# A change to a kernel

A Trainium2 kernel in raw Bass. Each change is traced through the code before it is run; then its result is given, and at the end why.

## The inputs

From the reference program:

~~~python
kernel_name = 'mk_xattn_ffn_d2_seqx_r8_df4a0a'
~~~

The reference program's inputs, by name, type and shape:

~~~text
x: float32 [64, 64, 128]
ctx_768: float32 [64, 64, 96]
mask_BxS_bf1: bool [64, 64]
mask_BxS2_bf1: bool [64, 64]
L0_xattn_Wq: float32 [128, 128]
L0_xattn_Wk: float32 [96, 128]
L0_xattn_Wv: float32 [96, 128]
L0_xattn_W_film_in: float32 [128, 256]
L0_xattn_b_film_in: float32 [256]
L0_xattn_W_film_out: float32 [128, 256]
L0_xattn_b_film_out: float32 [256]
L0_xattn_g_norm_in: float32 [128]
L0_xattn_b_norm_in: float32 [128]
L0_xattn_g_norm_out: float32 [128]
L0_xattn_b_norm_out: float32 [128]
L0_xattn_g_ffn: float32 [128]
L0_xattn_b_ffn: float32 [128]
L0_xattn_W1: float32 [128, 512]
L0_xattn_b1: float32 [512]
L0_xattn_W2: float32 [512, 128]
L0_xattn_b2: float32 [128]
L0_xattn_log_dt: float32 [128]
L0_xattn_A_re: float32 [128, 64]
L0_xattn_A_im: float32 [128, 64]
L0_xattn_C_re: float32 [128, 64]
L0_xattn_C_im: float32 [128, 64]
L0_xattn_D_skip: float32 [128]
L0_xattn_mod_gate: float32 []
L0_ffn_rw1: float32 [128, 512]
L0_ffn_rb1: float32 [512]
L0_ffn_rw2: float32 [512, 8]
L0_ffn_rb2: float32 [8]
L0_ffn_ew1: float32 [8, 128, 512]
L0_ffn_eb1: float32 [8, 512]
L0_ffn_ew2: float32 [8, 512, 128]
L0_ffn_eb2: float32 [8, 128]
L1_xattn_Wq: float32 [128, 128]
L1_xattn_bq: float32 [128]
L1_xattn_Wk: float32 [96, 128]
L1_xattn_bk: float32 [128]
L1_xattn_Wv: float32 [96, 128]
L1_xattn_bv: float32 [128]
L1_xattn_Wo: float32 [128, 128]
L1_xattn_bo: float32 [128]
L1_xattn_scale: float32 [1]
L1_ffn_Wg: float32 [8, 128]
L1_ffn_W1: float32 [8, 256, 128]
L1_ffn_b1: float32 [8, 256]
L1_ffn_A1: float32 [8, 16, 128]
L1_ffn_B1: float32 [8, 256, 16]
L1_ffn_W2: float32 [8, 128, 256]
L1_ffn_b2: float32 [8, 128]
L1_ffn_A2: float32 [8, 16, 256]
L1_ffn_B2: float32 [8, 128, 16]
L1_ffn_W3: float32 [8, 256, 128]
L1_ffn_b3: float32 [8, 256]
L1_ffn_A3: float32 [8, 16, 128]
L1_ffn_B3: float32 [8, 256, 16]
~~~

## The kernel

This version passes the check below. Parts that the changes do not touch are left out, as marked.

~~~python
from contextlib import ExitStack
import numpy as np
import concourse.bass as bass
from concourse import mybir
F32 = mybir.dt.float32
U8 = mybir.dt.uint8
I32 = mybir.dt.int32
U32 = mybir.dt.uint32
F32R = mybir.dt.float32r
ALU = mybir.AluOpType
ACT = mybir.ActivationFunctionType
AX = mybir.AxisListType
P = 128
B, T, D = 64, 64, 128
DC = 96
NT = B * T // P
TB = 4
# ... lines 18 to 22 left out
HID = 512
NE = 8
CAP = 512
HE = 256
# ... lines 27 to 33 stand in the diff
TWO_PI = 2.0 * np.pi
ROUND = float(1.5 * 2 ** 23)
VEC = {}
# ... lines 37 to 42 left out
class Steps:
    def __init__(self, eng, sem):
        self.eng, self.sem, self.n = eng, sem, 0
# ... lines 46 to 57 left out
    def clear(self):
        self.wait()
        self.eng.sem_clear(self.sem)
        self.n = 0
class Marks:
    def __init__(self, eng, sem):
        self.eng, self.sem, self.n = eng, sem, 0
# ... lines 65 to 70 left out
class Chip:
    def __init__(self, nc, ctx):
        self.nc, self.ctx = nc, ctx
        self.own, self.before = [], []
    def sb(self, name, shape, dt=F32, ctx=None):
        return (ctx or self.ctx).enter_context(self.nc.sbuf_tensor(name, shape, dt))
    def ps(self, name, shape, ctx, dt=F32):
        return ctx.enter_context(self.nc.psum_tensor(name, shape, dt))
    def sem(self, name):
        self.own.append(self.nc.alloc_semaphore(name=name))
        return self.own[-1]
# ... lines 82 to 86 left out
        self.own, self.before = [], self.own
class Tile:
    def __init__(self, t, k, j, fixed):
        self.t, self.k, self.j, self.fixed = t, k, j, fixed
# ... lines 91 to 106 left out
def after(eng, sem, n):
    if not isinstance(n, int) or n > 0:
        eng.wait_ge(sem, n)
def wide(ap, shape):
    return ap.to_broadcast(shape)
def block_statistics(dve, step, src, w):
    for k in range(TB):
        step.did(dve.bn_stats(w["st"][:, k, :], src[:, k, :]))
# ... lines 115 to 118 left out
def inverse_root(pool, step, w, done):
    v, r = w["v"][:], w["rstd"][:]
    step.then(pool.tensor_scalar(v, w["mv"][:, :, 1], EPS, None, ALU.add))
    n = v.shape[1]
    pool.tensor_tensor(r, v, w["half"][:, 0:n], ALU.pow).then_inc(done, 1)
def normalise_block(dve, out, src, w):
# ... lines 125 to 130 stand in the diff
        mk8 = C.sb("mk8", [P, NT, T], U8, ctx)
        tm8 = C.sb("tm8", [NT, P], U8, ctx)
        tmf = C.sb("tmf", [NT, P], ctx=ctx)
# ... lines 134 to 143 left out
        st = C.sb("st", [P, NT, 6], ctx=ctx)
        w = {n: C.sb("w_" + n, [P, NT] + k, ctx=ctx) for n, k in (("mv", [2]), ("v", []), ("a", []), ("rstd", []))}
        shift = C.sb("shift", [P, NT], ctx=ctx)
        w2 = {"mv": C.sb("w_mv2", [P, NT, 2], ctx=ctx), "v": C.sb("w_v2", [P, NT], ctx=ctx), "a": w["a"], "rstd": G.rstd2, "half": G.half}
        w["half"] = G.half
        psv = C.ps("psv", [P, 512], ctx)
        pst = C.ps("pst", [P, 512], ctx)
        psw = C.ps("psw", [P, 512], ctx)
        s = {n: C.sem("setup_" + n) for n in (
            "kin", "vec", "masks", "film", "rest", "zero", "ident", "vec_ps", "vec_sb",
# ... lines 154 to 161 stand in the diff
                xv = A["x"].rearrange("(n b) t d -> (b t) n d", b=2)
                for k in range(4):
                    sp.dma_start(G.X[:, 8 * k:8 * k + 8, :], xv[:, 8 * k:8 * k + 8, :]).then_inc(x_loaded[k], 16)
                for k, name in enumerate(("L0_xattn_W_film_in", "L0_xattn_W_film_out")):
                    sp.dma_start(film0[:, 256 * k:256 * k + 256], A[name]).then_inc(s["film"], 16)
                for k, name in enumerate(("L0_xattn_b_film_in", "L0_xattn_b_film_out")):
# ... lines 168 to 172 left out
                for b2 in range(2):
                    src = bass.AP(m.tensor, b2 * T, [[0, T], [2 * T, NT], [1, T]])
                    sp.dma_start(mk8[T * b2:T * b2 + T, :, :], src).then_inc(s["masks"], 16)
# ... lines 176 to 179 left out
                for dst, src in loads:
                    sp.dma_start(dst, src).then_inc(s["rest"], 16)
                fold.sync(sp)
# ... lines 183 to 187 left out
            def _(pool):
                pool.memset(G.ident[:], 0.0).then_inc(s["zero"], 1)
                pool.memset(G.triu[:], 1.0).then_inc(s["zero"], 1)
                pool.memset(G.ones[:], 1.0).then_inc(s["zero"], 1)
                pool.memset(G.onesrow[:], 1.0).then_inc(s["zero"], 1)
                pool.wait_ge(s["zero"], 4)
                pool.affine_select(out=G.ident[:], in_=G.ident[:], compare_op=ALU.not_equal, fill=1.0,
# ... lines 195 to 200 stand in the diff
                pool.memset(G.half[:], -0.5).then_inc(s["ident"], 1)
                step = Steps(pool, s["step"])
                pool.wait_ge(s["var"], 1)
# ... lines 204 to 207 left out
                var2 = w2["mv"][:, :, 1]
                step.then(pool.tensor_tensor(var2, w["rstd"][:], w["rstd"][:], ALU.mult))
                step.then(pool.tensor_tensor(var2, var2, w["mv"][:, :, 1], ALU.mult))
                inverse_root(pool, step, w2, s["root"])
# ... lines 212 to 223 left out
                pool.wait_ge(s["pool"], 4)
            @block.tensor
            def _(pe):
# ... lines 227 to 243 stand in the diff
            @block.scalar
            def _(act):
                act.dma_start(kin[:, 0, :], A["L0_xattn_A_re"]).then_inc(s["kin"], 16)
# ... lines 247 to 249 left out
                for name, (at, n) in VEC.items():
                    src = A[name]
                    if len(src.shape) == 1:
                        src = src.rearrange("(c p) -> c p", p=D)
                    else:
                        src = src.rearrange("e (c p) -> (e c) p", p=D)
                    act.dma_start(vrow[at:at + n, :], src).then_inc(s["vec"], 16)
                act.preload_act_table(ACT.Exp)
                act.wait_ge(s["vec_ps"], 1)
                act.activation(G.vec[:], psv[:, 0:NVEC], ACT.Copy).then_inc(s["vec_sb"], 1)
                act.wait_ge(s["vec_sb"], 1)
                at = VEC["L0_xattn_log_dt"][0]
                act.activation(G.dt[:], G.vec[:, at:at + 1], ACT.Exp).then_inc(s["exp"], 1)
                act.wait_ge(s["args"], 1)
# ... lines 264 to 285 stand in the diff
            def _(dve):
                step = Steps(dve, s["dve"])
                for k in range(4):
# ... lines 289 to 297 left out
                dve.wait_ge(s["exp"], 1)
# ... lines 299 to 312 left out
                dve.wait_ge(s["exp"], 2)
# ... lines 314 to 358 left out
                dve.wait_ge(s["ident"], 11)
# ... lines 360 to 367 left out
def first_attention(nc, C, A, G):
    scale = 1.0 / float(np.sqrt(DH0).astype(np.float32))
    with ExitStack() as ctx:
# ... lines 371 to 377 left out
        rs, at, abd = two("rs", [P, 2, H0]), two("at", [P, P]), two("abd", [P, P])
# ... lines 379 to 388 left out
        loaded = [C.sem(f"att0_ctx_loaded{j}") for j in range(2)]
        again = [C.sem(f"att0_ctx_again{j}") for j in range(2)]
        ctx_v = A["ctx_768"].rearrange("b t d -> (b t) d")
        with nc.Block() as block:
            @block.sync
            def _(sp):
                def rows(t):
                    return ctx_v[bass.ds(t * P, P), :]
                def slot(x):
                    a, c = x.by(3), x.by(-1)
                    if a.real():
                        after(sp, s["turned"], a.t - 1)
                        sp.dma_start(cs[a.j][:], rows(a.t)).then_inc(loaded[a.j], 16)
# ... lines 402 to 410 left out
            def _(pool):
                step = Steps(pool, s["pool"])
                for j in range(2):
                    for m in (kb[j], abd[j], at[j]):
                        pool.memset(m[:], 0.0).then_inc(s["zero"], 1)
                    pool.memset(us[j][:], 1.0).then_inc(s["zero"], 1)
# ... lines 417 to 443 left out
            def _(pe):
                pe.wait_ge(s["zero"], 8)
                def slot(x):
                    turn, qk, score, attn, vec, film = (x.by(d) for d in (3, 2, 1, -1, -2, -3))
                    if turn.real():
# ... lines 449 to 451 left out
                        pe.wait_ge(loaded[j], (turn.k + 1) * 16)
                        pe.transpose(psa[j][0:DC, P:2 * P], cs[j][:], G.ident[:]).then_inc(s["turned"], 1)
# ... lines 454 to 476 left out
                    if attn.real():
                        pe.wait_ge(s["attn"], attn.t + 1)
                        after(pe, s["u_sb"], attn.t - 1)
                        pe.transpose(psb[attn.j][:, 0:P], at[attn.j][:], G.ident[:]).then_inc(s["attn_turned"], 1)
                march(slot, -3, NT + 3)
            @block.scalar
            def _(act):
                act.preload_act_table(ACT.Exp)
                copy = lambda out, in_: act.activation(out, in_, ACT.Copy)
                def slot(x):
                    turn, qk, attn, vec, film = (x.by(d) for d in (3, 2, -1, -2, -3))
                    if turn.real():
                        j = turn.j
                        act.wait_ge(s["turned"], turn.t + 1)
# ... lines 491 to 496 left out
                    if x.real():
                        act.wait_ge(s["diff"], x.t + 1)
                        act.activation(ee[x.j][:], dd[x.j][:], ACT.Exp, scale=scale).then_inc(s["exp"], 1)
# ... lines 500 to 520 left out
            def _(dve):
                dve.wait_ge(s["zero"], 8)
# ... lines 523 to 542 left out
                def slot(x):
                    t, j, p = x.t, x.j, x.by(-1)
                    if p.real():
                        dve.wait_ge(s["exp"], p.t + 1)
# ... lines 547 to 563 left out
                    if x.real():
                        done = [replace(x, 0, sc[j], h, found) for h in range(2)]
# ... lines 566 to 569 left out
                    if x.real():
                        done += [replace(x, 0, sc[j], h, found) for h in range(2, H0)]
                        for r in range(1, KTOP // 8):
                            found = top(x, r, wk_[j], done)
                            done = [replace(x, r, wk_[j], h, found) for h in range(H0)]
                        last[t] = done[-1]
                march(slot, 0, NT + 1)
def toeplitz(G, sp, row, done):
    src = bass.AP(G.kd.tensor, T - row, [[0, 2], [P, D], [1, T]])
    whole = G.toe[:]
    pitch = whole.ap[0][0]
    dst = bass.AP(whole.tensor, whole.offset + row * pitch, [[T * pitch, 2], [T, D], [1, T]])
    sp.dma_start(dst, src).then_inc(done, 16)
def convolution(nc, C, A, G):
    CH = 16
    NG = D // CH
    with ExitStack() as ctx:
        psy = [C.ps(f"psy{j}", [P, CH, NT], ctx) for j in range(4)]
# ... lines 588 to 590 left out
        with nc.Block() as block:
# ... lines 592 to 599 left out
            def _(pe):
                for g in range(NG):
                    after(pe, s["y_film"], g - 3)
                    for c in range(CH):
                        for b2 in range(2):
                            rows = slice(T * b2, T * b2 + T)
                            mm = pe.matmul(psy[g % 4][rows, c, :], G.toe[rows, g * CH + c, :], G.XM[rows, :, g * CH + c],
# ... lines 607 to 609 left out
            def _(dve):
                for g in range(NG + 1):
                    if g < NG:
                        dve.wait_ge(s["y"], g + 1)
                        after(dve, s["y_shift"], g - 1)
                        dve.tensor_tensor(ym[g % 2][:], psy[g % 4][:].rearrange("p c b -> p b c"),
                                          G.FO[:, :, g * CH:g * CH + CH], ALU.mult).then_inc(s["y_film"], 1)
                    if g > 0:
                        q = g - 1
                        dve.wait_ge(s["y_film"], q + 1)
# ... lines 620 to 704 stand in the diff
        xs = [C.sb(f"comb_xs{j}", [P, TB, D], ctx=ctx) for j in range(2)]
        ln = [{n: C.sb(f"comb_{n}{j}", [P, TB] + k, ctx=ctx) for n, k in (("st", [6]), ("mv", [2]), ("v", []), ("rstd", []))} | {"half": G.half}
              for j in range(2)]
        pst = [C.ps(f"comb_pst{j}", [P, TB * P], ctx) for j in range(2)]
# ... lines 709 to 713 left out
        with nc.Block() as block:
# ... lines 715 to 755 left out
            def _(act):
                for b in range(NBLK):
                    act.wait_ge(s["turned"], b + 1)
                    act.activation(G.XF[:, b * TB * P:(b + 1) * TB * P], pst[b % 2][:], ACT.Copy).then_inc(s["turned_sb"], 1)
def turn_rows(nc, C, G, tag):
    with ExitStack() as ctx:
        xs = [C.sb(f"{tag}xs{j}", [P, TB, D], ctx=ctx) for j in range(2)]
        full = {n: C.sb(tag + n, [P, NT] + k, ctx=ctx) for n, k in (("st", [6]), ("mv", [2]), ("v", []), ("rstd", []))}
        def part(b, n=1):
            return {k: m[:, b * TB:(b + n) * TB] for k, m in full.items()} | {"half": G.half}
        HALF = NBLK // 2
        pst = [C.ps(f"{tag}pst{j}", [P, TB * P], ctx) for j in range(2)]
        s = {n: C.sem(tag + n) for n in ("var", "root", "xs", "turned", "turned_sb", "dve", "pool")}
        with nc.Block() as block:
# ... lines 770 to 776 left out
            def _(dve):
                step = Steps(dve, s["dve"])
                for b in range(NBLK):
                    block_statistics(dve, step, G.X[:, b * TB:(b + 1) * TB, :], part(b)).then_inc(s["var"], 1)
                for b in range(NBLK):
                    dve.wait_ge(s["root"], b // HALF + 1)
                    after(dve, s["turned"], b - 1)
                    normalise_block(dve, xs[b % 2], G.X[:, b * TB:(b + 1) * TB, :], part(b)).then_inc(s["xs"], 1)
            @block.tensor
            def _(pe):
                for b in range(NBLK):
                    pe.wait_ge(s["xs"], b + 1)
                    after(pe, s["turned_sb"], b - 1)
                    for k in range(TB):
                        mm = pe.transpose(pst[b % 2][:, k * P:(k + 1) * P], xs[b % 2][:, k, :], G.ident[:])
                    mm.then_inc(s["turned"], 1)
            @block.scalar
            def _(act):
                act.preload_act_table(ACT.Copy)
                for b in range(NBLK):
                    act.wait_ge(s["turned"], b + 1)
                    act.activation(G.XF[:, b * TB * P:(b + 1) * TB * P], pst[b % 2][:], ACT.Copy).then_inc(s["turned_sb"], 1)
# ... lines 799 to 820 left out
def routing_memory(C, ctx, tag, G):
    idx = C.sb(tag + "idx", [P, NT], ctx=ctx)
    w = {"m": C.sb(tag + "m", [P, 2, NT], ctx=ctx), "e": C.sb(tag + "e", [P, NT, NE], ctx=ctx),
         "idx": [idx[:], idx[:]], "d": C.sb(tag + "d", [P, NT], ctx=ctx),
# ... lines 825 to 831 stand in the diff
    with ExitStack() as ctx:
        def two(name, shape):
            return [C.sb(f"{name}{j}", shape, ctx=ctx) for j in range(2)]
        w1, rw1 = C.sb("w1", [D, HID], ctx=ctx), C.sb("rw1", [D, HID], ctx=ctx)
        w2, rw2 = C.sb("w2", [P, NH, D], ctx=ctx), C.sb("rw2", [P, NH, 32], ctx=ctx)
# ... lines 837 to 845 left out
        sel = C.sb("rt_sel", [P, NT, NE], ctx=ctx)
# ... lines 847 to 849 left out
        spare = C.sb("rt_spare", [P, 2, NT], ctx=ctx)
        empty = C.sb("rt_empty", [P, NE * CAP // P, ROW], ctx=ctx)
# ... lines 852 to 854 left out
        pst = C.ps("mlp_pst", [P, TB * P], ctx)
        psh = [C.ps(f"mlp_psh{c}", [P, TB * P], ctx) for c in range(NH)]
        psy = [C.ps(f"mlp_psy{j}", [P, TB, D], ctx) for j in range(2)]
        psg = C.ps("rt_psg", [P, TB * P], ctx)
# ... lines 859 to 865 stand in the diff
            return 0 <= t < NBLK
        with nc.Block() as block:
            @block.sync
            def _(sp):
                sp.wait_ge(s["padded"], 1)
                for dst, src in ((w1[:], A["L0_xattn_W1"]), (w2[:], A["L0_xattn_W2"].rearrange("(c p) d -> p c d", p=P)),
# ... lines 872 to 876 left out
                    sp.dma_start(dst, src).then_inc(s["weights"], 16)
                sp.wait_ge(s["zeros"], 1)
                sp.wait_ge(s["empty"], 1)
                sp.dma_start(G.slots_in[0:NE * CAP, :].rearrange("(p r) d -> p r d", p=P), empty[:]).then_inc(s["cleared"], 16)
                for k in range(2):
# ... lines 882 to 891 stand in the diff
                step = Steps(pool, s["pool"])
                step.then(pool.tensor_tensor(pick[:], G.ident[:, 0:NE], G.ident[:, 32:32 + NE], ALU.add))
                for c in range(2, NH):
                    step.then(pool.tensor_tensor(pick[:], pick[:], G.ident[:, 32 * c:32 * c + NE], ALU.add))
                pool.sem_inc(s["pick"], 1)
                pool.iota(empty_i[:], pattern=[[1, NE * CAP // P]], base=-NE * CAP, channel_multiplier=NE * CAP // P).then_inc(s["spare"], 1)
                pool.iota(spare_i[:], pattern=[[P * NT, 2], [1, NT]], base=NE * CAP, channel_multiplier=NT).then_inc(s["spare"], 1)
                pool.memset(empty[:], 0.0).then_inc(s["zeros"], 1)
                clear(pool)
# ... lines 901 to 912 left out
            def _(pe):
                pe.wait_ge(s["weights"], 8 * 16)
                for t in range(-1, NBLK + 3):
                    if blk(t + 1):
# ... lines 917 to 920 left out
                        for k in range(TB):
                            mm = pe.transpose(pst[:, k * P:(k + 1) * P], xs[j][:, k, :], G.ident[:])
                        mm.then_inc(s["turned"], 1)
                    if blk(t):
                        pe.wait_ge(s["xf"], t + 1)
                        for c in range(NH):
                            after(pe, r_sb[c], t - 2)
                            pe.matmul(psh[c][:], w1[:, c * P:(c + 1) * P], xf[t % 2][:], start=True, stop=True).then_inc(h_ps[c], 1)
# ... lines 929 to 962 left out
                pe.wait_ge(s["sel"], 1)
                pe.matmul(psl[:, 1, :, :], G.triu[:], sel[:], start=True, stop=False)
                pe.matmul(psl[:, 1, :, :], G.ones[:], run[1][:], start=False, stop=True).then_inc(s["pos"], 1)
            @block.scalar
            def _(act):
                act.preload_act_table(ACT.Gelu)
                for t in range(-1, NBLK + 3):
# ... lines 970 to 977 left out
                    if blk(t - 3):
                        b = t - 3
                        act.wait_ge(s["logits"], b + 1)
                        act.activation(lgt[:, b * TB:(b + 1) * TB, :].rearrange("p k t -> p (k t)"), psg[:], ACT.Copy).then_inc(s["logits_sb"], 1)
                    if blk(t - 2):
                        b = t - 2
                        act.wait_ge(s["turned1"], b + 1)
                        act.activation(xf1[b % 2][:], pst[:], ACT.Identity).then_inc(s["xf1"], 1)
# ... lines 986 to 989 left out
                act.activation(w["d"][:], w["d"][:], ACT.Exp).then_inc(s["exp"], 1)
            @block.vector
            def _(dve):
                step = Steps(dve, s["dve"])
                dve.wait_ge(s["spare"], 2)
                step.did(dve.tensor_copy(spare[:], spare_i[:]))
                step.did(dve.tensor_copy(G.row[:, :, HOME], spare_i[:, 0, :]))
                dve.wait_ge(s["zeros"], 1)
                dve.tensor_copy(empty[:, :, HOME], empty_i[:]).then_inc(s["empty"], 1)
                dve.wait_ge(s["weights"], 8 * 16)
                for t in range(-2, NBLK + 2):
# ... lines 1001 to 1010 left out
                    if blk(close):
# ... lines 1012 to 1014 left out
                        dve.tensor_tensor(xt, xt, psy[close % 2][:], ALU.add).then_inc(s["y_taken"], 1)
# ... lines 1016 to 1036 left out
                src, k = 0, 1
                while k < NT:
                    dve.tensor_copy(run[1 - src][:, 0:k, :], run[src][:, 0:k, :])
                    step.then(dve.tensor_tensor(run[1 - src][:, k:NT, :], run[src][:, k:NT, :], run[src][:, 0:NT - k, :], ALU.add))
                    src, k = 1 - src, 2 * k
                assert src == 1
                dve.sem_inc(s["sel"], 1)
                dve.wait_ge(s["exp"], 1)
                weigh(dve, step, w)
                dve.wait_ge(s["pos"], 1)
# ... lines 1047 to 1049 left out
                step.then(dve.tensor_tensor(sel[:], psl[:, 1, :, :], wide(base[:].unsqueeze(1), [P, NT, NE]), ALU.add))
                slot, keep = w["m"][:, 0, :], w["m"][:, 1, :]
                for k in range(2):
                    oh = w["oh"][k]
                    step.then(dve.tensor_tensor(lg[:], oh[:], sel[:], ALU.mult))
# ... lines 1055 to 1059 left out
                    step.then(dve.tensor_tensor(keep, spare[:, k, :], keep, ALU.mult))
                    step.then(dve.tensor_tensor(keep, spare[:, k, :], keep, ALU.subtract))
                    step.then(dve.tensor_tensor(slot, slot, keep, ALU.add))
                    step.then(dve.tensor_copy(G.slot_in[:, k, :], slot))
def prepare_biases(C, A, tag, name, ctx):
    gs = C.sb(tag + "gs", [P, NBLK, TB, 32], ctx=ctx)
    bd = C.sb(tag + "bd", [P, TB, D], ctx=ctx)
    zero, loaded = C.sem(tag + "zero"), C.sem(tag + "loaded")
    def clear(pool):
        pool.memset(bd[:], 0.0).then_inc(zero, 1)
        pool.memset(gs[:], 0.0).then_inc(zero, 1)
    def load(sp):
        sp.wait_ge(zero, 2)
        for k in range(TB):
# ... lines 1074 to 1088 stand in the diff
                def _(pool):
                    beside(pool)
            @block.tensor
            def _(pe):
                pe.wait_ge(s["gs"], 1)
                for half in range(2):
                    for k in range(NBLK // 2):
                        b = half * (NBLK // 2) + k
                        mm = pe.transpose(pst[half][:, k, :], gs[:, b, :, :].rearrange("p k e -> p (k e)"), G.ident[:])
                    mm.then_inc(s["turned"], 1)
                for b in range(NBLK):
# ... lines 1100 to 1114 stand in the diff
                for b in range(NBLK):
                    dve.wait_ge(s["y"], b + 1)
                    rows = G.X[:, b * TB:(b + 1) * TB, :]
                    dve.tensor_tensor(rows, rows, psy[b % len(psy)][:], ALU.add).then_inc(s["x"], 1)
def send_rows(C, G):
    sent = C.sem("rows_sent")
    def send(pool):
        for t in range(NT):
            for k in range(2):
                pool.indirect_dma_start(G.slots_in, bass.IndirectOffsetOnAxis(ap=G.slot_in[:, k, t:t + 1], axis=0),
                                        G.row[:, t, :], None).then_inc(sent, 16)
        pool.wait_ge(sent, 2 * NT * 16)
    return send
def first_experts(nc, C, A, G):
    eb1 = VEC["L0_ffn_eb1"][0]
    S = CAP // P
    with ExitStack() as ctx:
        w1 = [C.sb(f"ew1{j}", [D, HID], ctx=ctx) for j in range(2)]
        w2 = [C.sb(f"ew2{j}", [P, 4, D], ctx=ctx) for j in range(2)]
# ... lines 1134 to 1141 left out
        psh = [C.ps(f"ex_psh{c}", [P, CAP], ctx) for c in range(4)]
        pst = C.ps("ex_pst", [P, CAP], ctx)
        psy = [C.ps(f"ex_psy{j}", [P, S, D], ctx) for j in range(2)]
# ... lines 1145 to 1147 left out
        loaded = [C.sem(f"ex_weights{j}") for j in range(2)]
# ... lines 1149 to 1151 left out
        with nc.Block() as block:
            @block.sync
            def _(sp):
                for e in range(NE):
# ... lines 1156 to 1160 left out
                    sp.dma_start(w1[j][:], A["L0_ffn_ew1"][e]).then_inc(loaded[j], 16)
                    sp.dma_start(w2[j][:], A["L0_ffn_ew2"][e].rearrange("(c p) d -> p c d", p=P)).then_inc(loaded[j], 16)
# ... lines 1163 to 1174 left out
            def _(pe):
                def turn(e):
                    pe.wait_ge(rows[e % 2], (e // 2 + 1) * 16)
                    after(pe, s["turned_sb"], e)
                    for k in range(S):
                        mm = pe.transpose(pst[:, k * P:(k + 1) * P], xr[e % 2][:, k, 0:D], G.ident[:])
                    mm.then_inc(s["turned"], 1)
                turn(0)
                for e in range(NE):
                    j = e % 2
                    pe.wait_ge(loaded[j], (e // 2 + 1) * 32)
                    pe.wait_ge(s["turned_sb"], e + 1)
                    for c in range(4):
                        after(pe, h_sb[c], e)
                        pe.matmul(psh[c][:], w1[j][:, c * P:(c + 1) * P], xt[j][:], start=True, stop=True).then_inc(h_ps[c], 1)
# ... lines 1190 to 1208 left out
            def _(dve):
# ... lines 1210 to 1230 left out
                for e in range(NE):
                    dve.wait_ge(s["turned"], e + 1)
                    dve.tensor_copy(xt[e % 2][:], pst[:]).then_inc(s["turned_sb"], 1)
# ... lines 1234 to 1237 left out
def second_attention(nc, C, A, G):
# ... lines 1239 to 1241 left out
    with ExitStack() as ctx:
# ... lines 1243 to 1255 left out
        sm, ri, rc, rt, of = two("sm", [P, H1]), two("ri", [P, H1]), two("rc", [P, H1, DH1]), two("rt", [P, P]), two("of", [P, P])
# ... lines 1257 to 1267 left out
        with nc.Block() as block:
            @block.sync
            def _(sp):
                for dst, name in ((wq, "Wq"), (wk, "Wk"), (wv, "Wv"), (wo, "Wo")):
                    sp.dma_start(dst[:], A["L1_xattn_" + name]).then_inc(s["weights"], 16)
# ... lines 1273 to 1275 left out
            def _(pool):
# ... lines 1277 to 1284 left out
                pool.sem_inc(s["zero"], 1)
                for j in range(2):
                    step.then(pool.memset(vb[j][:], 0.0))
                pool.sem_inc(s["zero"], 1)
# ... lines 1289 to 1378 left out
            def _(act):
# ... lines 1380 to 1382 left out
                ident = ACT.Identity
                def exp(g, half):
# ... lines 1385 to 1446 left out
                        dve.tensor_reduce(sm[x.j][:], pp[x.j][:], AX.X, ALU.add).then_inc(s["sums"], 1)
# ... lines 1448 to 1451 left out
                        dve.tensor_tensor(of[c.j][:], pso[:, 0:P], rt[c.j][:], ALU.mult).then_inc(s["of"], 1)
# ... lines 1453 to 1462 left out
def second_router(nc, C, A, G, clear, load):
    with ExitStack() as ctx:
# ... lines 1465 to 1471 left out
        with nc.Block() as block:
# ... lines 1473 to 1480 left out
            def _(pe):
                pe.wait_ge(s["wg"], 16)
                pe.transpose(psw[:], wg[:], G.ident[0:NE, 0:NE]).then_inc(s["wg_ps"], 1)
# ... lines 1484 to 1488 left out
            def _(act):
                act.preload_act_table(ACT.Exp)
                act.wait_ge(s["wg_ps"], 1)
                act.activation(wgt[:], psw[:], ACT.Copy).then_inc(s["wg_sb"], 1)
                act.wait_ge(s["d"], 1)
                act.activation(w["d"][:], w["d"][:], ACT.Exp).then_inc(s["exp"], 1)
            @block.vector
            def _(dve):
# ... lines 1497 to 1501 left out
                dve.wait_ge(s["exp"], 1)
                weigh(dve, step, w)
def second_experts(nc, C, A, G):
    b1i, b3i = VEC["L1_ffn_b1"][0], VEC["L1_ffn_b3"][0]
    NC = HE // P
    with ExitStack() as ctx:
        def two(name, shape, dt=F32):
# ... lines 1509 to 1514 left out
        psy = [C.ps(f"e1_psy{j}", [P, TB, D], ctx) for j in range(2)]
        s = {n: C.sem("e1_" + n) for n in ("w_high", "w_low", "x_high", "x_low", "y", "y_sum", "stored")}
        h_ps = [[C.sem(f"e1_h{m}_ps{c}") for c in range(NC)] for m in (1, 3)]
        silu = [C.sem(f"e1_silu{c}") for c in range(NC)]
        hh_sb = [C.sem(f"e1_hh{c}") for c in range(NC)]
        with nc.Block() as block:
# ... lines 1521 to 1540 left out
            def _(pe):
                def product(e, n, j):
                    after(pe, s["y_sum"], n - 1)
                    for c in range(NC):
                        pe.wait_ge(hh_sb[c], n + 1)
                        for k in range(TB):
                            mm = pe.matmul(psy[j][:, k, :], hh[j][:, c, k * P:(k + 1) * P], G.w2[:, e, c, :],
                                           start=(c == 0 and k == 0), stop=(c == NC - 1), skip_group_check=True)
                    mm.then_inc(s["y"], 1)
# ... lines 1550 to 1578 left out
            def _(pool):
# ... lines 1580 to 1583 left out
                for e in range(NE):
                    pool.wait_ge(s["w_high"], e + 1)
                    pool.tensor_tensor(wl[e % 2][:], G.w13[:, e, :, :, :], wh[e % 2][:].bitcast(F32), ALU.subtract).then_inc(s["w_low"], 1)
            @block.vector
            def _(dve):
                def cut(e):
                    dve.tensor_copy(wh[e % 2][:], G.w13[:, e, :, :, :]).then_inc(s["w_high"], 1)
# ... lines 1591 to 1618 left out
def program(nc, A, out, last=99):
    with ExitStack() as ctx:
        C, G = Chip(nc, ctx), Globals()
        G.kd = nc.dram_tensor("s4d_kernel", (D, P), F32, kind="Internal").ap()
        G.slots_in = nc.dram_tensor("slots_in", (NE * CAP + 2 * B * T, ROW), F32, kind="Internal").ap()
        G.planes = nc.dram_tensor("planes", (NE * CAP + 2 * B * T, D), F32, kind="Internal").ap()
        G.out = out
        G.X = C.sb("X", [P, NT, D])
        G.row = C.sb("XT", [P, NT, ROW])
        G.XT = G.row[:, :, 0:D]
        G.ctxT = C.sb("ctxT", [DC, B * T])
        G.ident = C.sb("ident", [P, P])
        G.triu = C.sb("triu", [P, P])
        G.ones = C.sb("ones", [P, P])
        G.onesrow = C.sb("onesrow", [1, P])
        G.iota8 = C.sb("iota8", [P, NE])
        G.vec = C.sb("vec", [P, NVEC])
        G.tmask = C.sb("tmask", [P, NT])
        G.mg = C.sb("mg", [P, 1])
        G.dt = C.sb("dt", [P, 1])
        G.rstd2 = C.sb("rstd2", [P, NT])
        G.half = C.sb("minus_half", [P, NT])
        G.w13 = C.sb("w13_folded", [D, NE, 2, HE // P, P])
        G.w2 = C.sb("w2_folded", [P, NE, HE // P, D])
# ... lines 1643 to 1661 left out
        with ExitStack() as late:
            G.XF = C.sb("XF", [D, B * T], ctx=late)
            G.gate = C.sb("gate", [P, NT, NE], ctx=late)
            G.slot_in = C.sb("slot_in", [P, 2, NT], dt=U32, ctx=late)
# ... lines 1666 to 1675 stand in the diff
                C.end_phase()
            if last >= 7:
                combine_rows(nc, C, G)
# ... lines 1679 to 1681 left out
            if last >= 8:
                turn_rows(nc, C, G, "turn3_")
                C.end_phase()
                with ExitStack() as ctx2:
                    memory, clear, load = prepare_biases(C, A, "gb1_", "L1_ffn_b2", ctx2)
                    second_router(nc, C, A, G, clear, load)
                    C.end_phase()
                    add_gated_biases(nc, C, G, "gb1_", memory)
# ... lines 1690 to 1694 left out
def kernel(**inputs):
# ... lines 1696 to 1699 left out
    for name, a in inputs.items():
        a = np.ascontiguousarray(a)
        arrays[f"in_{name}"] = a
        args[name] = nc.dram_tensor(f"in_{name}", a.shape, mybir.dt.from_np(a.dtype), kind="ExternalInput").ap()
# ... lines 1704 to 1707 left out
~~~

## The check

Each version is built for the chip and then run in the instruction-level simulator with its race detector on. The run must end, and the outputs must be finite and agree with the reference within bounds. A version can fail by a data race, a semaphore race, a deadlock, NaN or inf, wrong values, a read of memory that it has not written, or a refusal by the build. The simulator fills memory that was never written with NaN and refuses most reads of bytes that still belong to an earlier tile.

## Change 1, to the kernel above

~~~diff
--- before.py
+++ after.py
@@ -27,7 +27,6 @@
 R = 16
 ROW = D + 4
 HOME, FIRST, PROB = D, D + 1, D + 2
-EARLY = 5
 EPS = 1e-5
 MASKED = -1e30
 TAKEN = -3e38
@@ -125,6 +124,88 @@
     for k in range(TB):
         m = dve.tensor_scalar(out[:, k, :], src[:, k, :], w["mv"][:, k, 0:1], w["rstd"][:, k:k + 1], ALU.subtract, ALU.mult)
     return m
+class Fold:
+    NC = HE // P
+    DEPTH = 3
+    def __init__(self, C, A, G, ctx):
+        self.A, self.G = A, G
+        NC = self.NC
+        def sb(name, shape, n):
+            return [C.sb(f"fold_{name}{j}", shape, ctx=ctx) for j in range(n)]
+        self.wr, self.w2r = sb("wr", [P, 2, NC, D], self.DEPTH), sb("w2r", [D, HE], self.DEPTH)
+        self.br, self.b2r = (C.sb("fold_" + n, [P, NE, k], ctx=ctx) for n, k in (("br", P), ("b2r", 32)))
+        self.ar, self.a2 = C.sb("fold_ar", [P, NE, D], ctx=ctx), C.sb("fold_a2", [P, NE // 4, HE], ctx=ctx)
+        self.bt, self.bt2 = sb("bt", [P, P], 2), C.sb("fold_bt2", [P, NE // 4, P], ctx=ctx)
+        self.pst = C.ps("fold_pst", [P, 4, P], ctx)
+        self.ps1 = [C.ps(f"fold_ps1{j}", [P, 2 * NC, P], ctx) for j in range(2)]
+        self.ps2 = [C.ps(f"fold_ps2{j}", [P, NC, D], ctx) for j in range(2)]
+        self.s = {n: C.sem("fold_" + n) for n in ("zero", "factors", "bt2", "bt2_sb", "bt", "bt_sb", "w", "w_sb")}
+        self.loaded = [C.sem(f"fold_loaded{j}") for j in range(self.DEPTH)]
+        self.factors = 0
+    def clear(self, pool):
+        pool.memset(self.br[:], 0.0).then_inc(self.s["zero"], 1)
+        pool.memset(self.b2r[:], 0.0).then_inc(self.s["zero"], 1)
+    def sync(self, sp):
+        A, NC = self.A, self.NC
+        def part(dst, src):
+            sp.dma_start(dst, src).then_inc(self.s["factors"], 16)
+            self.factors += 16
+        self.load(sp, 0)
+        sp.wait_ge(self.s["zero"], 2)
+        for m, n in enumerate("13"):
+            for c in range(NC):
+                g = 32 * (m * NC + c)
+                part(self.br[:, :, g:g + R], A["L1_ffn_B" + n][:, c * P:c * P + P, :].rearrange("e p r -> p e r"))
+                part(self.ar[g:g + R, :, :], A["L1_ffn_A" + n].rearrange("e r d -> r e d"))
+        part(self.b2r[:, :, 0:R], A["L1_ffn_B2"].rearrange("e d r -> d e r"))
+        for i in range(4):
+            part(self.a2[32 * i:32 * i + R, :, :], A["L1_ffn_A2"].rearrange("(q i) r h -> i r q h", i=4)[i])
+        for e in range(1, NE):
+            after(sp, self.s["w"], e + 1 - self.DEPTH)
+            self.load(sp, e)
+    def load(self, sp, e):
+        j, A = e % self.DEPTH, self.A
+        for m, W in enumerate(("W1", "W3")):
+            sp.dma_start(self.wr[j][:, m, :, :], A["L1_ffn_" + W][e].rearrange("(c p) d -> p c d", p=P)).then_inc(self.loaded[j], 16)
+        sp.dma_start(self.w2r[j][:], A["L1_ffn_W2"][e]).then_inc(self.loaded[j], 16)
+    def turn_second(self, pe):
+        pe.wait_ge(self.s["factors"], 13 * 16)
+        for q in range(NE // 4):
+            mm = pe.transpose(self.pst[:, q, :], self.b2r[:, 4 * q:4 * q + 4, :].rearrange("d e r -> d (e r)"), self.G.ident[:])
+        mm.then_inc(self.s["bt2"], 1)
+    def turn(self, pe, e):
+        after(pe, self.s["bt2_sb"], 1)
+        after(pe, self.s["bt_sb"], e)
+        pe.transpose(self.pst[:, 2, :], self.br[:, e, :], self.G.ident[:]).then_inc(self.s["bt"], 1)
+    def product(self, pe, e):
+        b, j, NC, ident = e % self.DEPTH, e % 2, self.NC, self.G.ident
+        pe.wait_ge(self.loaded[b], (e // self.DEPTH + 1) * 3 * 16)
+        after(pe, self.s["w_sb"], e - 1)
+        pe.wait_ge(self.s["bt_sb"], e + 1)
+        for m in range(2):
+            for c in range(NC):
+                k, g = m * NC + c, 32 * (m * NC + c)
+                o = self.ps1[j][:, k, :]
+                pe.matmul(o, self.wr[b][:, m, c, :], ident[:], start=True, stop=False)
+                pe.matmul(o, self.ar[g:g + R, e, :], self.bt[j][g:g + R, :], start=False, stop=True)
+        for c in range(NC):
+            g, q = 32 * (e % 4), e // 4
+            o = self.ps2[j][:, c, :]
+            pe.matmul(o, self.w2r[b][:, c * P:(c + 1) * P], ident[:], start=True, stop=False)
+            mm = pe.matmul(o, self.a2[g:g + R, q, c * P:(c + 1) * P], self.bt2[g:g + R, q, :], start=False, stop=True)
+        mm.then_inc(self.s["w"], 1)
+    def keep_second(self, act):
+        act.wait_ge(self.s["bt2"], 1)
+        act.activation(self.bt2[:], self.pst[:, 0:NE // 4, :], ACT.Copy).then_inc(self.s["bt2_sb"], 1)
+    def keep_turned(self, act, e):
+        act.wait_ge(self.s["bt"], e + 1)
+        after(act, self.s["w"], e - 1)
+        act.activation(self.bt[e % 2][:], self.pst[:, 2, :], ACT.Copy).then_inc(self.s["bt_sb"], 1)
+    def keep_weights(self, act, e):
+        j, G = e % 2, self.G
+        act.wait_ge(self.s["w"], e + 1)
+        act.activation(G.w13[:, e, :, :, :].rearrange("d m c p -> d (m c) p"), self.ps1[j][:], ACT.Copy)
+        act.activation(G.w2[:, e, :, :], self.ps2[j][:], ACT.Copy).then_inc(self.s["w_sb"], 1)
 def setup(nc, C, A, G):
     with ExitStack() as ctx:
         vrow = C.sb("vrow", [NVEC, D], ctx=ctx)
@@ -154,8 +235,7 @@
             "exp", "args", "trig", "var", "root", "shift", "kpad", "kd", "dve", "act", "pool", "step", "tmf", "tm_ps",
             "wv", "wvt_ps", "wvt", "film_mg", "fold_ps", "fold")}
         x_loaded = [C.sem(f"setup_x{k}") for k in range(4)]
-        fold = Fold(C, A, G, "fold0_", list(range(EARLY)), 2, ctx)
-        fold.start(C, ctx, [C.sem(f"fold0_loaded{j}") for j in range(2)])
+        fold = Fold(C, A, G, ctx)
         with nc.Block() as block:
             @block.sync
             def _(sp):
@@ -195,6 +275,7 @@
                                    base=0, pattern=[[-1, P]], channel_multiplier=1).then_inc(s["ident"], 1)
                 pool.affine_select(out=G.triu[:], in_=G.triu[:], compare_op=ALU.is_gt, fill=0.0,
                                    base=0, pattern=[[1, P]], channel_multiplier=-1).then_inc(s["ident"], 1)
+                fold.clear(pool)
                 for e in range(NE):
                     pool.memset(G.iota8[:, e:e + 1], float(e - NE)).then_inc(s["ident"], 1)
                 pool.memset(kpad[:, 0:T], 0.0).then_inc(s["ident"], 1)
@@ -227,17 +308,18 @@
                 pe.wait_ge(s["ident"], 1)
                 pe.wait_ge(s["vec"], 16 * len(VEC))
                 pe.transpose(psv[:, 0:NVEC], vrow[:], G.ident[0:NVEC, 0:NVEC]).then_inc(s["vec_ps"], 1)
-                for i in range(EARLY + 1):
-                    if i < EARLY:
-                        fold.turn(pe, i)
-                    if i > 0:
-                        fold.product(pe, i - 1)
-                    if i == 2:
+                fold.turn_second(pe)
+                for e in range(NE + 1):
+                    if e < NE:
+                        fold.turn(pe, e)
+                    if e > 0:
+                        fold.product(pe, e - 1)
+                    if e == 3:
                         pe.wait_ge(s["tmf"], 1)
                         pe.transpose(pst[:, 0:NT], tmf[:], G.ident[0:NT, 0:NT]).then_inc(s["tm_ps"], 1)
                         pe.wait_ge(s["wv"], 16)
                         pe.transpose(psw[:, 0:DC], G.wv[:], G.ident[0:DC, 0:DC]).then_inc(s["wvt_ps"], 1)
-                    if i == 3:
+                    if e == 4:
                         pe.wait_ge(s["wvt"], 1)
                         pe.wait_ge(s["film_mg"], 1)
                         pe.matmul(psw[0:DC, :], wvt[:], fmg[:], start=True, stop=True).then_inc(s["fold_ps"], 1)
@@ -264,22 +346,23 @@
                 act.activation(kt[:, 3, :], kt[:, 0, :], ACT.Exp).then_inc(s["exp"], 1)
                 act.wait_ge(s["args"], 2)
                 act.activation(kt[:, 4:6, :], kt[:, 4:6, :], ACT.Sin).then_inc(s["trig"], 1)
-                for i in range(EARLY + 1):
-                    if i < EARLY:
-                        fold.keep_turned(act, i)
-                    if i > 0:
-                        fold.keep_weights(act, i - 1)
-                    if i == 2:
+                fold.keep_second(act)
+                for e in range(NE + 1):
+                    if e < NE:
+                        fold.keep_turned(act, e)
+                    if e > 0:
+                        fold.keep_weights(act, e - 1)
+                    if e == 3:
                         act.wait_ge(s["tm_ps"], 1)
                         act.activation(G.tmask[:], pst[:, 0:NT], ACT.Copy, scale=1.0 / H0).then_inc(s["vec_sb"], 1)
                         act.wait_ge(s["wvt_ps"], 1)
                         act.activation(wvt[:], psw[:, 0:DC], ACT.Copy).then_inc(s["wvt"], 1)
-                    if i == 3:
+                    if e == 4:
                         act.wait_ge(s["fold_ps"], 1)
                         act.activation(G.filmw[0:DC, :], psw[0:DC, :], ACT.Copy).then_inc(s["fold"], 1)
-                    if i == 0:
+                    if e == 0:
                         act.wait_ge(s["shift"], 1)
-                    for t in range(8 * i, min(8 * i + 8, NT)):
+                    for t in range(4 * e, min(4 * e + 4, NT)):
                         act.activation(G.XT[:, t, :], G.X[:, t, :], ACT.Identity, scale=w["rstd"][:, t:t + 1],
                                        bias=shift[:, t:t + 1])
             @block.vector
@@ -620,85 +703,6 @@
                         after(dve, s["y_sum"], q - 1)
                         dve.tensor_tensor(yn[q % 2][:], ym[q % 2][:], G.FO[:, :, D + q * CH:D + q * CH + CH],
                                           ALU.add).then_inc(s["y_shift"], 1)
-class Fold:
-    NC = HE // P
-    LOADS = 9
-    def __init__(self, C, A, G, tag, which, depth, ctx):
-        self.A, self.G, self.which, self.depth, self.tag = A, G, which, depth, tag
-        NC = self.NC
-        self.wr, self.w2r, self.br, self.b2r, self.ar, self.a2 = (
-            [C.sb(f"{tag}{name}{j}", shape, ctx=ctx) for j in range(depth)]
-            for name, shape in (("wr", [P, 2, NC, D]), ("w2r", [D, HE]), ("br", [P, 2, NC, R]), ("b2r", [D, R]),
-                                ("ar", [R, 2, D]), ("a2", [R, HE])))
-    def load(self, sp, i, done):
-        e, j, A = self.which[i], i % self.depth, self.A
-        for m, (W, Bn, An) in enumerate((("W1", "B1", "A1"), ("W3", "B3", "A3"))):
-            sp.dma_start(self.wr[j][:, m, :, :], A["L1_ffn_" + W][e].rearrange("(c p) d -> p c d", p=P)).then_inc(done, 16)
-            sp.dma_start(self.br[j][:, m, :, :], A["L1_ffn_" + Bn][e].rearrange("(c p) r -> p c r", p=P)).then_inc(done, 16)
-            sp.dma_start(self.ar[j][:, m, :], A["L1_ffn_" + An][e]).then_inc(done, 16)
-        sp.dma_start(self.w2r[j][:], A["L1_ffn_W2"][e]).then_inc(done, 16)
-        sp.dma_start(self.b2r[j][:], A["L1_ffn_B2"][e]).then_inc(done, 16)
-        sp.dma_start(self.a2[j][:], A["L1_ffn_A2"][e]).then_inc(done, 16)
-    def start(self, C, ctx, loaded=None):
-        tag = self.tag
-        self.bt = [C.sb(f"{tag}bt{j}", [R, 2 * self.NC + 1, P], ctx=ctx) for j in range(2)]
-        self.ps1 = [C.ps(f"{tag}ps1{j}", [P, 512], ctx) for j in range(2)]
-        self.ps2 = [C.ps(f"{tag}ps2{j}", [P, 512], ctx) for j in range(2)]
-        self.s = {n: C.sem(tag + n) for n in ("bt", "bt_sb", "w", "w_sb")}
-        self.loaded = loaded
-    def sync(self, sp):
-        for i in range(len(self.which)):
-            after(sp, self.s["w"], i + 1 - self.depth)
-            self.load(sp, i, self.loaded[i % self.depth])
-    def tensor(self, pe):
-        n = len(self.which)
-        for i in range(n + 1):
-            if i < n:
-                self.turn(pe, i)
-            if i > 0:
-                self.product(pe, i - 1)
-    def turn(self, pe, i):
-        b, j, NC = i % self.depth, i % 2, self.NC
-        if self.loaded:
-            pe.wait_ge(self.loaded[b], (i // self.depth + 1) * self.LOADS * 16)
-        after(pe, self.s["w_sb"], i - 1)
-        for m in range(2):
-            for c in range(NC):
-                k = m * NC + c
-                pe.transpose(self.ps1[j][0:R, k * P:(k + 1) * P], self.br[b][:, m, c, :], self.G.ident[:])
-        pe.transpose(self.ps2[j][0:R, 0:P], self.b2r[b][:], self.G.ident[:]).then_inc(self.s["bt"], 1)
-    def product(self, pe, i):
-        b, j, NC, ident = i % self.depth, i % 2, self.NC, self.G.ident
-        pe.wait_ge(self.s["bt_sb"], i + 1)
-        for m in range(2):
-            for c in range(NC):
-                k = m * NC + c
-                o = self.ps1[j][:, k * P:(k + 1) * P]
-                pe.matmul(o, self.wr[b][:, m, c, :], ident[:], start=True, stop=False)
-                pe.matmul(o, self.ar[b][:, m, :], self.bt[j][:, k, :], start=False, stop=True)
-        for c in range(NC):
-            o = self.ps2[j][:, c * D:(c + 1) * D]
-            pe.matmul(o, self.w2r[b][:, c * P:(c + 1) * P], ident[:], start=True, stop=False)
-            mm = pe.matmul(o, self.a2[b][:, c * P:(c + 1) * P], self.bt[j][:, 2 * NC, :], start=False, stop=True)
-        mm.then_inc(self.s["w"], 1)
-    def scalar(self, act):
-        n = len(self.which)
-        for i in range(n + 1):
-            if i < n:
-                self.keep_turned(act, i)
-            if i > 0:
-                self.keep_weights(act, i - 1)
-    def keep_turned(self, act, i):
-        j, NC = i % 2, self.NC
-        act.wait_ge(self.s["bt"], i + 1)
-        after(act, self.s["w"], i - 1)
-        act.activation(self.bt[j][:, 0:2 * NC, :], self.ps1[j][0:R, :].rearrange("r (k p) -> r k p", p=P), ACT.Copy)
-        act.activation(self.bt[j][:, 2 * NC, :], self.ps2[j][0:R, 0:P], ACT.Copy).then_inc(self.s["bt_sb"], 1)
-    def keep_weights(self, act, i):
-        e, j, NC, G = self.which[i], i % 2, self.NC, self.G
-        act.wait_ge(self.s["w"], i + 1)
-        act.activation(G.w13[:, e, :, :, :].rearrange("d m c p -> d (m c p)"), self.ps1[j][:], ACT.Copy)
-        act.activation(G.w2[:, e, :, :].rearrange("p c d -> p (c d)"), self.ps2[j][:, 0:NC * D], ACT.Copy).then_inc(self.s["w_sb"], 1)
 def combine_rows(nc, C, G):
     with ExitStack() as ctx:
         ya = C.sb("comb_y", [P, 2, NT, D], ctx=ctx)
@@ -825,7 +829,7 @@
          "oh": [C.sb(tag + f"oh{k}", [P, NT, NE], ctx=ctx) for k in range(2)],
          "p": C.sb(tag + "p", [P, 2, NT], ctx=ctx), "gate": G.gate[:]}
     return w
-def first_mlp_and_router(nc, C, A, G, clear, load, fold):
+def first_mlp_and_router(nc, C, A, G, clear, load):
     gv, bv = VEC["L0_xattn_g_ffn"][0], VEC["L0_xattn_b_ffn"][0]
     b1, rb1 = VEC["L0_xattn_b1"][0], VEC["L0_ffn_rb1"][0]
     NH = HID // P
@@ -859,7 +863,7 @@
         psl = psh[0][:].rearrange("p (a n e) -> p a n e", a=2, n=NT)
         s = {n: C.sem("mlp_" + n) for n in (
             "weights", "xs", "turned", "xf", "y", "y_taken", "biased", "xn", "turned1", "xf1", "logits", "logits_sb", "summed", "pick", "padded",
-            "d", "exp", "sel", "pos", "dve", "pool", "spare", "zeros", "empty", "cleared", "fold")}
+            "d", "exp", "sel", "pos", "dve", "pool", "spare", "zeros", "empty", "cleared")}
         var, root = ([C.sem(f"mlp_{n}{q}") for q in range(3)] for n in ("var", "root"))
         h_ps, h_sb, r_ps, r_sb = ([C.sem(f"mlp_{n}{c}") for c in range(NH)] for n in ("h_ps", "h_sb", "r_ps", "r_sb"))
         def blk(t):
@@ -882,10 +886,7 @@
                     plane = G.planes[NE * CAP + k * B * T:NE * CAP + (k + 1) * B * T, :].rearrange("(p r) d -> p r d", p=P)
                     sp.dma_start(plane, empty[:, :, 0:D]).then_inc(s["cleared"], 16)
                 load(sp)
-                for i in range(len(fold.which)):
-                    fold.load(sp, i, s["fold"])
                 sp.wait_ge(s["cleared"], 3 * 16)
-                sp.wait_ge(s["fold"], len(fold.which) * fold.LOADS * 16)
             @block.gpsimd
             def _(pool):
                 pool.memset(rw2[:], 0.0).then_inc(s["padded"], 1)
@@ -1074,15 +1075,13 @@
             sp.dma_start(bd[32 * k:32 * k + NE, k, :], A[name]).then_inc(loaded, 16)
         sp.wait_ge(loaded, TB * 16)
     return (gs, bd), clear, load
-def add_gated_biases(nc, C, G, tag, memory, beside=None, fold=None):
+def add_gated_biases(nc, C, G, tag, memory, beside=None):
     with ExitStack() as ctx:
         gs, bd = memory
         gt = C.sb(tag + "gt", [P, NBLK, P], ctx=ctx)
         pst = [C.ps(f"{tag}pst{j}", [P, NBLK // 2, P], ctx) for j in range(2)]
-        psy = [C.ps(f"{tag}psy{j}", [P, TB, D], ctx) for j in range(2 if fold else 6)]
+        psy = [C.ps(f"{tag}psy{j}", [P, TB, D], ctx) for j in range(6)]
         s = {n: C.sem(tag + n) for n in ("gs", "turned", "turned_sb", "y", "x")}
-        if fold:
-            fold.start(C, ctx)
         with nc.Block() as block:
             if beside:
                 @block.gpsimd
@@ -1100,15 +1099,11 @@
                     pe.wait_ge(s["turned_sb"], b // (NBLK // 2) + 1)
                     after(pe, s["x"], b - len(psy) + 1)
                     pe.matmul(psy[b % len(psy)][:], gt[:, b, :], bd[:], start=True, stop=True).then_inc(s["y"], 1)
-                if fold:
-                    fold.tensor(pe)
             @block.scalar
             def _(act):
                 for half in range(2):
                     act.wait_ge(s["turned"], half + 1)
                     act.activation(gt[:, half * NBLK // 2:(half + 1) * NBLK // 2, :], pst[half][:], ACT.Copy).then_inc(s["turned_sb"], 1)
-                if fold:
-                    fold.scalar(act)
             @block.vector
             def _(dve):
                 dve.tensor_copy(gs[:, :, :, 0:NE], G.gate[:].rearrange("p (b k) e -> p b k e", k=TB)).then_inc(s["gs"], 1)
@@ -1666,10 +1661,9 @@
             if last >= 3:
                 with ExitStack() as ctx2:
                     memory, clear, load = prepare_biases(C, A, "gb0_", "L0_ffn_eb2", ctx2)
-                    fold = Fold(C, A, G, "fold1_", list(range(EARLY, NE)), NE - EARLY, ctx2)
-                    first_mlp_and_router(nc, C, A, G, clear, load, fold)
+                    first_mlp_and_router(nc, C, A, G, clear, load)
                     C.end_phase()
-                    add_gated_biases(nc, C, G, "gb0_", memory, send_rows(C, G), fold)
+                    add_gated_biases(nc, C, G, "gb0_", memory, send_rows(C, G))
                     C.end_phase()
             if last >= 6:
                 first_experts(nc, C, A, G)
~~~

### Trace

1. Hunks in order.
- `EARLY` goes.
- A new `Fold` stands before `setup`. It has `wr`/`w2r` 3 deep, shared `br`, `b2r`, `ar`, `a2`, two `bt`, one `bt2`, PSUM `pst`, `ps1` x2 and `ps2` x2, eight semaphores and three `loaded`.
- `setup` builds `Fold(C, A, G, ctx)`.
- Pool gains `fold.clear`, two memsets on `zero`.
- The PE loop goes to `NE + 1` trips, with its insertions at e = 3 and 4.
- The ACT loop changes alike, with XT rows four per trip.
- The old `Fold` goes.
- `first_mlp_and_router` loses `fold`, its loads and its semaphore.
- `add_gated_biases` loses `fold`; `psy` is 6 deep.
- `program` drops the second fold.

2. Names. Do any readers of removed names remain? `EARLY`, `fold.start`, `fold.which` and `LOADS` have no printed use left. The second-bias call already ran without `fold`. `s["fold"]` in `setup` is a separate key and remains. The calls match the new signatures.

3. Factor loads. `sync` issues, for m in 2 and c in 2, two parts each, so 8. `b2r` adds 1 and `a2` adds 4, giving 13. `turn_second` waits for `13 * 16` = 208, exactly the total, so no partial count can meet it. The memsets of `br` and `b2r` come first through `sp.wait_ge(self.s["zero"], 2)`.

4. Unwritten bytes. The transpose of `br[:, e, :]` reads 128 columns, of which 64 are loaded (0:16, 32:48, 64:80, 96:112). The memset covers the rest. `b2r[:, 4q:4q+4, :]` is alike. `ar` and `a2` have no memset. Product reads only `self.ar[g:g + R, e, :]` and `self.a2[g:g + R, q, ...]` with g in 0, 32, 64, 96, and exactly those rows are loaded. `bt` and `bt2` are written whole by ACT. No NaN enters.

5. Values. For e = 5: q = 1 and g = 32. `a2[32:48, 1]` comes from `(q i)` with i = 1, index 5. `bt2[32:48, 1]` is the transpose of `b2r` column group 1 of experts 4..7, which is B2[5] transposed. The output is [128 h, D], as w2 needs. For w13, `ar` [R, D] as stationary with `bt` [R, P] gives [D, P], matching the identity product of `wr`. Indices k = 0..3 fill `ps1` [P, 4, P], and `(m c)` in the copy agrees.

6. Operand rules. Stationary and moving operands start at the same partition g, one of 0/32/64/96, with 16 rows, which is a legal row tile. The Trainium skill's PSUM page warns about two different row tiles writing one bank at once. Each 16-row matmul here stands between 128-row matmuls covering every row group, so two small row tiles never follow one another. Each group is `start=True` then `start=False` on the same columns before the next start in that bank, so no open sum loses its bits.

7. Load ring. e = 0 goes at once, and e = 1, 2 have thresholds -1 and 0. e = 3 waits for `w` 1, meaning product 0 has read slot 0. e = 7 waits for `w` 5, meaning product 4 has read slot 1. `loaded[j]` rises 48 per trip and the wait is `(e // 3 + 1) * 48`, so e = 7 needs 144 on slot 1 after loads 1, 4, 7. Load e + 3 is issued only after PE passed load e's wait, so increments of two loads do not mix.

8. The `bt` handshake. turn(0) waits for `bt2_sb` 1, so PE does not write `pst` while ACT copies columns 0:2 of the same bank. turn(e) waits for `bt_sb` e, so ACT has left slot 2. keep_turned(e) waits for `bt` e+1 and `w` e-1, so product(e-2) has finished with `bt[e % 2]`. product(e) waits for `bt_sb` e+1. At e = 7 these are 8, 6 and 8, all reached.

9. Deadlock? PE trip e does turn(e), product(e-1); ACT does keep_turned(e), keep_weights(e-1). product(e-1) needs `w_sb` e-2, given in ACT trip e-2. At trip 3 PE waits for `tmf` and `wv`, then ACT answers `tm_ps` and `wvt_ps` in its own trip 3. At trip 4 PE waits for `wvt`, already given in ACT trip 3. The last trip, 8, does product(7) and keep_weights(7).

10. SP is now held longer: load(7) needs product 4, PE trip 5, past the wait for `film_mg`. Its producer's lines are left out, as are SP's lines after `fold.sync(sp)`. The `film` and `rest` loads are printed ahead of that call. No cycle can be shown from printed lines.

11. Pool. `fold.clear` adds no count to `ident`: 2 selects, 8 iota columns and `kpad` make the first 11, as `dve.wait_ge(s["ident"], 11)` expects.

12. `ps1` and `ps2`. product(e) waits for `w_sb` e-1, so ACT may still be copying expert e-1 from the other buffer. `ps1` entries are 2048 bytes, a full bank each. `ps2` entries are 2 x 128 x 4 = 1024 bytes each, formerly 2048. Could both lie in one bank? `bt_sb` e+1 comes before keep_weights(e-1) in ACT order, so it does not separate the two accesses. If the allocator packs 1 KiB tensors, PE writes and ACT reads would meet in one bank. Placement is not printed, so this stays an open risk. The bytes themselves are disjoint.

13. Space. PSUM in `setup` is 3 + 1 + 2 + at most 2 = 8 banks, which fits either way. The new SBUF is 6144 + 3072 + 4096 + 1024 + 4096 + 2048 + 1024 + 1024 = 22528 bytes per partition. The old first fold had 4096 + 2048 + 512 + 128 + 2048 + 2048 + 5120 = 16000. Growth is 6.4 KiB; the phase total cannot be formed.

14. XT rows. range(4e, 4e+4) over e = 0..7 covers 0..31, and e = 8 is empty. `shift` is awaited at e = 0, before the first row.

15. Removed part. SP in the router loses only the fold loads and their wait; `cleared` 48 stays. `add_gated_biases` has `pst` 2 + `psy` 6 = 8 banks. The wait `after(pe, s["x"], b - 5)` protects `psy[b % 6]`. `w13` and `w2` are complete for all eight experts before `setup` ends.

16. Weighing. Counts, ring distances, addressing and zero fill close. The riskiest new access is PE writing `ps2[e % 2]` beside ACT's copy of the other one. `after(pe, self.s["w_sb"], e - 1)` closes it for the bytes, while the bank depends on unprinted placement. The forecast is a pass, with a bank conflict as the main alternative.

Verdict before the run: it passes the check (chance of passing: 66 in 100).

### Result

The version failed with a data race.

~~~text
PsumBankConflict: PSUM bank conflict (core 0): PE WRITE(fold_ps10) and the earlier PE WRITE(fold_ps10) both use PSUM bank 4, partitions 0-31, and nothing orders them: the earlier instruction is PE instruction #7 and engine PE is only synchronized with PE instructions through #4. PSUM collision: two Tensor Engine matmuls from different row tiles (stationary operands at SBUF partitions 0 and 32, tiling mode 32x128) write the same PSUM bank quadrant (partitions 0-127 and 0-127) without ordering. The PE array runs different row tiles of one tiling mode concurrently; on trn2 this is NRT error 1004 (PSUM_COLLISION) at 4 or more fp32 columns per matmul and silently wrong sums at 1-2 columns.
Prior Instruction I-181 :  PE Matmult out=[dt.float32@fold_ps10_set:[[512, 128], [1, 128]]] in=[dt.float32@fold_bt0_set:[[128, 16], [1, 128]], dt.float32@fold_ar_set:[[1024, 16], [1, 128]]] start_tensor_calc=False stop_tensor_calc=True tile_size=(32, 128) tile_position=(0, 0) 
Current Instruction I-183 :  PE Matmult out=[dt.float32@fold_ps10_set+128:[[512, 128], [1, 128]]] in=[dt.float32@fold_bt0_set+4096:[[128, 16], [1, 128]], dt.float32@fold_ar_set+32768:[[1024, 16], [1, 128]]] start_tensor_calc=False stop_tensor_calc=True tile_size=(32, 128) tile_position=(32, 0) 
~~~

## Trying a fix

Both writes named are low-rank matmuls of product(0) into `fold_ps10`, bank 4: g = 0 goes to columns 0:128 and g = 32 to 128:256. Their stationary rows start at partitions 0 and 32 in mode 32x128. The 128-row identity matmul between them, on which step 6 relied, signals nothing, and PE is synchronized only through #4. The new `ar[g:g + R, e, :]` and `bt[j][g:g + R, :]` set this off; formerly every rank operand began at partition 0. A repair can complete each tile before the next in that bank, for g = 0, 32, 64, 96. A counted wait does it and keeps the packed factors. `ps2` has one g per expert, but its 1 KiB buffers may share a bank across experts; a full bank each excludes that.

~~~diff
--- before.py
+++ after.py
@@ -139,6 +139,6 @@
         self.pst = C.ps("fold_pst", [P, 4, P], ctx)
         self.ps1 = [C.ps(f"fold_ps1{j}", [P, 2 * NC, P], ctx) for j in range(2)]
-        self.ps2 = [C.ps(f"fold_ps2{j}", [P, NC, D], ctx) for j in range(2)]
-        self.s = {n: C.sem("fold_" + n) for n in ("zero", "factors", "bt2", "bt2_sb", "bt", "bt_sb", "w", "w_sb")}
+        self.ps2 = [C.ps(f"fold_ps2{j}", [P, 2 * NC, D], ctx) for j in range(2)]
+        self.s = {n: C.sem("fold_" + n) for n in ("zero", "factors", "bt2", "bt2_sb", "bt", "bt_sb", "w", "w_sb", "tile")}
         self.loaded = [C.sem(f"fold_loaded{j}") for j in range(self.DEPTH)]
         self.factors = 0
@@ -188,5 +188,8 @@
                 o = self.ps1[j][:, k, :]
                 pe.matmul(o, self.wr[b][:, m, c, :], ident[:], start=True, stop=False)
-                pe.matmul(o, self.ar[g:g + R, e, :], self.bt[j][g:g + R, :], start=False, stop=True)
+                after(pe, self.s["tile"], (2 * NC - 1) * e + k if k > 0 else 0)
+                low = pe.matmul(o, self.ar[g:g + R, e, :], self.bt[j][g:g + R, :], start=False, stop=True)
+                if k < 2 * NC - 1:
+                    low.then_inc(self.s["tile"], 1)
         for c in range(NC):
             g, q = 32 * (e % 4), e // 4
@@ -206,5 +209,5 @@
         act.wait_ge(self.s["w"], e + 1)
         act.activation(G.w13[:, e, :, :, :].rearrange("d m c p -> d (m c) p"), self.ps1[j][:], ACT.Copy)
-        act.activation(G.w2[:, e, :, :], self.ps2[j][:], ACT.Copy).then_inc(self.s["w_sb"], 1)
+        act.activation(G.w2[:, e, :, :], self.ps2[j][:, 0:self.NC, :], ACT.Copy).then_inc(self.s["w_sb"], 1)
 def setup(nc, C, A, G):
     with ExitStack() as ctx:
~~~

Each expert adds three increments to `tile`, and tile k > 0 waits for 3e + k, so all four row tiles of a `ps1` bank finish in turn; every increment is awaited. Reuse of a buffer by expert e + 2 is already ordered through `w_sb`. PSUM becomes 3 + 1 + 2 + 2 = 8 banks, exactly full, and `keep_weights` copies only the first `self.NC` planes of `ps2`. Remaining risks are one more semaphore and a stall at the left-out `film_mg` producer that the first fault hid. Chance of passing: 82 in 100.

The patched version passed the check.

The run bears out the cause: with the counted waits the check passes; the patched version was not run on a chip. It removes the reported fault by ordering the four row tiles of one `ps1` bank, while the packed factors and both `ps1` buffers stay. Whether a chip would have run those tiles together without the waits is not shown, since a full-array matmul stands between them. The padding of `ps2` was not tested alone, so nothing shows that it was needed. The stall feared at the `film_mg` producer, a guess at left-out lines, did not occur.

## Why change 1 failed

The rule that decides is on the Trainium skill's PSUM page: different row tiles may not write one PSUM bank at the same time, and software has to synchronise them. Before the change the small operands all lay at partition 0, so they formed one row tile and queue order was enough.

The page measures harm for concurrent row tiles. Whether the full-array matmul between separates them on a chip is not settled and not run.

The trace in hindsight. Step 6 went wrong. It cited the right rule, then closed it with "Each 16-row matmul here stands between 128-row matmuls covering every row group, so two small row tiles never follow one another." That a full-array matmul orders its neighbours was assumed. The page asks software to synchronise different row tiles, and the loop has no wait between k = 0 and k = 1. The four values of g and the single 2048-byte bank of `ps1`, which step 12 computed, were both in the printed code. Step 12 looked at the bank for PE against ACT and did not return to PE against PE.

Step 12's open question, whether `ps2[0]` and `ps2[1]` share a bank, is not settled by any run. The patched version gives each a full bank, so that risk is absent there. Step 16 ranked that possible conflict highest and forecast a pass. The byte sums in step 13 recount correctly.

To carry over. When small-K matmuls move to operands at different 32-partition starts, list the PSUM bank and quadrants each writes, and between different row tiles of one tiling mode require separate banks or quadrants, or a real wait or an explicit drain; a full-array matmul between them does not satisfy the checker.
